# A change to a kernel

A Trainium2 kernel in raw Bass. Each change is traced through the code before it is run; then its result is given, and at the end why.

## The inputs

From the reference program:

~~~python
kernel_name = 'mk_xattn_ffn_d1_seqx_r4_8e2e26'
~~~

The reference program's inputs, by name, type and shape:

~~~text
x: float32 [4, 512, 256]
ctx_768: float32 [4, 512, 192]
L0_xattn_Wq: float32 [256, 256]
L0_xattn_bq: float32 [256]
L0_xattn_Wk: float32 [192, 256]
L0_xattn_bk: float32 [256]
L0_xattn_Wv: float32 [192, 256]
L0_xattn_bv: float32 [256]
L0_ffn_Wr: float32 [8, 256]
L0_ffn_W1: float32 [8, 1024, 256]
L0_ffn_b1: float32 [8, 1024]
L0_ffn_W2: float32 [8, 256, 1024]
L0_ffn_b2: float32 [8, 256]
~~~

## The kernel

This version passes the check below. Parts that the changes do not touch are left out, as marked.

~~~python
import math
from contextlib import ExitStack
import concourse.bass as bass
from concourse import mybir
F32 = mybir.dt.float32
F16 = mybir.dt.float16
BF16 = mybir.dt.bfloat16
I32 = mybir.dt.int32
ALU = mybir.AluOpType
ACT = mybir.ActivationFunctionType
AX = mybir.AxisListType
P = 128
B, LQ, D = 4, 512, 256
LK, TXT = 512, 192
E, M = 8, 1024
# ... lines 16 to 18 left out
QT = LQ // P
# ... lines 20 to 26 left out
N = NT * P
META = 4
ROW = D + META
TR = 2 * P
REGION = TR + N
# ... lines 32 to 38 left out
FIRST_E = E - 1
MINI = -(-((B - 2) * LQ - FIRST_E * (P - 1)) // P)
EARLY = -(-(2 * (B - 1) * LQ - MINI * P - E * (TR - 1)) // TR)
BLOCKS = (2 * N - MINI * P - EARLY * TR + E * (P - 1)) // P
SINGLES = E - 1
PAIRS = (BLOCKS - SINGLES) // 2
LATE = PAIRS + SINGLES
SLOTS = EARLY + LATE + MINI
FIRST_LATE = MINI + EARLY
SEG = 2 * E
XB = 2
MB = 6
WARM = 14
def expert_tiles():
# ... lines 53 to 55 left out
    first = list(range(EARLY + LATE, SLOTS))
    return first + pairs[:alone] + [s for both in zip(pairs[alone:-1], singles) for s in both] + pairs[-1:]
TILES = expert_tiles()
NTILES = len(TILES)
LAST = NTILES - 1
def is_pair(t):
    return TILES[t] < EARLY + PAIRS
def halves(t):
    return 2 if is_pair(t) else 1
def width(t):
    return P * halves(t)
# ... lines 67 to 90 left out
def build(nc, x, ctxT, WqT, bq, WkT, WvB, WrT, W1T, b1, W2T, b2, rows, out):
    uses = projection_order()
    with ExitStack() as ctx:
        def psum(name, shape, dt=F32):
            return ctx.enter_context(nc.psum_tensor(name, shape, dt))
        def sem(name):
            return ctx.enter_context(nc.semaphore(name))
# ... lines 98 to 104 left out
        before = sb("before", [P, P], BF16)
# ... lines 106 to 134 left out
        row_of = sb("row_of", [P, SLOTS], I32)
# ... lines 136 to 170 left out
        gates = sb("gates", [P, 4, 2])
        attn = ExitStack()
        def sa(name, shape, dt=F32):
            return sb(name, shape, dt, attn)
        staged = sa("staged", [P, RING, DC * M])
        qT = sa("qT", [P, DC, LQ])
        v_sb = sa("v_sb", [P, KT, D])
        probs = sa("probs", [P, 2, LK])
        probsT = sa("probsT", [P, 2, KT, P])
        bq_sb = sa("bq_sb", [P, DC])
        qb_sb = sa("qb_sb", [P, 2])
        b1q = sa("b1q", [P, E, MC])
        negmax = sa("negmax", [P, NT])
        rowsum = sa("rowsum", [P, NT])
        rowinv = sa("rowinv", [P, NT])
        ctx_sb = [w[:, e, :].bitcast(F32).rearrange("p (c n) -> p c n", c=2) for w, e in ((w1h, E - 2), (w2l, E - 1))]
        x_sb = [x_own[:]] + [w[:, e, :].bitcast(F32).rearrange("p (q d) -> p q d", q=QT) for w, e in ((w2h, E - 2), (w1h, E - 1))]
        stages = [staged[:, k, :] for k in range(RING)]
        stages.append(w2l[:, E - 3:E - 1, :].rearrange("p a n -> p (a n)").bitcast(F32))
        xn = w2h[:, E - 1, :].bitcast(F32).rearrange("p (q d) -> p q d", q=QT)
        wqT_sb = w1h[:, E - 1, 0:M].bitcast(F32).rearrange("p (c n) -> p c n", c=DC)
        wkT_sb = w1h[:, E - 1, M:2 * M].bitcast(F32).rearrange("p (c n) -> p c n", c=DC)
        wv_sb = w1l[:, E - 1, 0:M].bitcast(F32).rearrange("p (c n) -> p c n", c=2)
        a_sb = w1l[:, E - 1, M:2 * M].bitcast(F32).rearrange("p (c n) -> p c n", c=DC)
        attn.close()
        moe = ExitStack()
        def sm(name, shape, dt=F32):
            return sb(name, shape, dt, moe)
        gh = sm("gh", [P, 2, MC, TR], F16)
        b2_sb = sm("b2_sb", [P, E, D])
        y1 = sm("y1", [P, 2, D])
        y2 = sm("y2", [P, 2, 2, D])
        late_hot = sm("late_hot", [P, LATE, SEG])
        unused = sm("unused", [P, DC * M - 6 * D - LATE * SEG])
        g = sm("g", [P, MC, TR])
        xT = sm("xT", [P, XB, 2 * DC, TR], F16)
        gl = sm("gl", [P, 2, MC, TR], F16)
        late_row, late_end = (sm(name, [P, LATE, SEG]) for name in ("late_row", "late_end"))
        moe.close()
        proj = [psum(f"proj{i}", [P, 512]) for i in range(2)]
        s_ps = [psum(f"s_ps{i}", [P, 512]) for i in range(2)]
        t_ps = [psum(f"t_ps{i}", [P, 512]) for i in range(2)]
        o_ps = [psum(f"o_ps{i}", [P, 512]) for i in range(2)]
        h_ps = [s_ps[0], s_ps[1], t_ps[0], t_ps[1]]
        y_ps = o_ps
        wqk_in = sem("wqk_in")
        wv_in = sem("wv_in")
        ones_row = sem("ones_row")
        wr_in = sem("wr_in")
        b_in = sem("b_in")
        x_in = [sem(f"x_in{i}") for i in range(XBUF)]
        ctx_in = [sem(f"ctx_in{i}") for i in range(2)]
        b2_in = sem("b2_in")
        prep = sem("prep")
        busy_set = sem("busy_set")
        consts = sem("consts")
        qb_ready = sem("qb_ready")
        b1q_ready = sem("b1q_ready")
        proj_full = sem("proj_full")
        proj_free = [sem(f"proj_free{i}") for i in range(2)]
        stats1_ready = sem("stats1_ready")
        stats2_ready = sem("stats2_ready")
        ln_var = sem("ln_var")
        ln_rstd = sem("ln_rstd")
        xn_ready = sem("xn_ready")
        ln2_var = sem("ln2_var")
        ln2_rstd = sem("ln2_rstd")
        xn2_ready = sem("xn2_ready")
        s_full = sem("s_full")
        max_ready = sem("max_ready")
        p_ready = sem("p_ready")
        t_full = sem("t_full")
        pt_ready = sem("pt_ready")
        inv_ready = sem("inv_ready")
        o_full = sem("o_full")
        x2_ready = sem("x2_ready")
        gap_ready = sem("gap_ready")
        ratio_ready = sem("ratio_ready")
        row_split = sem("row_split")
        pads_set = sem("pads_set")
# ... lines 251 to 256 stand in the diff
        down_ready = sem("down_ready")
        high_ready = sem("high_ready")
        low_ready = sem("low_ready")
        chain = sem("chain")
        tables_ready = sem("tables_ready")
        spare_set = sem("spare_set")
        stored = sem("stored")
        added = sem("added")
        xt_in = [sem(f"xt_in{i}") for i in range(XB)]
        meta_in = [sem(f"meta_in{i}") for i in range(MB)]
        h_full = sem("h_full")
        g_ready = sem("g_ready")
        gs_ready = sem("gs_ready")
        y_full = sem("y_full")
        y_ready = sem("y_ready")
        g_high = sem("g_high")
        y_biased = sem("y_biased")
        gated = sem("gated")
        warmed = sem("warmed")
        def bank_of(*use):
            return proj[uses[use] % 2]
        def unit_tiles(u):
            e = u // 2
            return (w1h[:, e, :], w1l[:, e, :]) if u % 2 == 0 else (w2h[:, e, :], w2l[:, e, :])
        def rows_in(t):
            return 16 * (t // XB + 1)
        def metas_in(t):
            return 16 * (t // MB + 1)
        def split_of(t, m):
            return GROUPS[t] + m // chunks(t) + 1
        block = ctx.enter_context(nc.Block())
        @block.sync
        def _(sp):
            def load_unit(u):
                earlier = [k for k in range(u) if STAGE[k] == STAGE[u]]
                if earlier:
                    sp.wait_ge(low_ready, earlier[-1] + 1)
                src = W1T[u // 2] if u % 2 == 0 else W2T[u // 2]
                c = DC if u % 2 == 0 else MC
                sp.dma_start(stages[STAGE[u]].rearrange("p (c n) -> p c n", c=c),
                             src.rearrange("(c p) n -> p c n", p=P)).then_inc(staged_in[STAGE[u]], 16)
            def load_ctx(b):
                if b >= 2:
                    sp.wait_ge(s_full, QT * (b - 1))
                sp.dma_start(ctx_sb[b % 2][:, 0, :], ctxT[b, 0:P, :]).then_inc(ctx_in[b % 2], 16)
                sp.dma_start(ctx_sb[b % 2][0:TXT2, 1, :], ctxT[b, P:TXT, :]).then_inc(ctx_in[b % 2], 16)
            def load_x(b):
                if b >= XBUF:
                    sp.wait_ge(xn2_ready, b - XBUF + 1)
                    sp.wait_ge(stored, 16 * (b - XBUF + 1))
                sp.dma_start(x_sb[b % XBUF], x[b].rearrange("(t p) d -> p t d", p=P)).then_inc(x_in[b % XBUF], 16)
            load_x(0)
            sp.dma_start(wqT_sb[:, :, 0:D], WqT.rearrange("(c p) n -> p c n", p=P)).then_inc(wqk_in, 16)
            sp.dma_start(wkT_sb[:, :, 0:FEAT], WkT.rearrange("(c p) n -> p c n", p=P)).then_inc(wqk_in, 16)
            load_ctx(0)
            sp.dma_start(wv_sb[:, 0, :], WvB[0:P, :]).then_inc(wv_in, 16)
            sp.dma_start(wv_sb[0:FEAT - P, 1, :], WvB[P:FEAT, :]).then_inc(wv_in, 16)
            load_unit(0)
            load_unit(1)
            load_x(1)
            sp.dma_start(wr_sb[:], WrT.rearrange("(c p) n -> p c n", p=P)).then_inc(wr_in, 16)
            load_unit(2)
            load_unit(3)
            load_ctx(1)
            load_unit(4)
            sp.wait_ge(proj_full, uses["qb", 0, 0] + 1)
            load_x(2)
            for u in range(5, UNITS):
                load_unit(u)
                if u == 6:
                    load_ctx(2)
                if u == 8:
# ... lines 329 to 341 stand in the diff
                             rows[bass.ds(first, wide), D:ROW].rearrange("(h p) d -> p h d", p=P)).then_inc(meta_in[t % MB], 16)
            sp.wait_ge(tables_ready, 1)
            sp.wait_ge(pads_set, 16 * E)
            for i in range(4):
                sp.wait_ge(sent[i], 16 * QT)
            sp.wait_ge(s_full, QT * B)
# ... lines 348 to 362 stand in the diff
            sp.wait_ge(spare_set, 16)
            sp.wait_ge(stored, 16 * B)
            sp.wait_ge(added, 16 * BEFORE[NTILES])
        @block.gpsimd
        def _(pool):
            nc.gpsimd.memset(busy[:], 1.0).then_inc(busy_set, 1)
            nc.gpsimd.memset(ident[:], 0.0).then_inc(prep, 1)
            nc.gpsimd.memset(ones[:], 1.0).then_inc(prep, 1)
            nc.gpsimd.memset(send[0][:], 0.0).then_inc(prep, 1)
            nc.gpsimd.memset(ones32[:], 1.0)
            nc.gpsimd.memset(half[:], -0.5)
            nc.gpsimd.memset(euler[:], math.e)
            nc.gpsimd.memset(none[:], 0.0)
            nc.gpsimd.memset(again[:], 0.0)
            nc.gpsimd.memset(sq[:], 0.0)
            nc.gpsimd.memset(warm[:], 0.0)
            nc.gpsimd.memset(slot_min[:, PAIRS:LATE], float(PAIRS))
            nc.gpsimd.memset(slot_wide[:, 0:PAIRS], float(TR))
            nc.gpsimd.memset(slot_wide[:, PAIRS:LATE], float(P))
            exact = dict(allow_small_or_imprecise_dtypes=True)
            nc.gpsimd.iota(spare[:], pattern=[[P, 2]], base=N, channel_multiplier=1).then_inc(prep, 1)
            pool.wait_ge(prep, 4)
            nc.gpsimd.tensor_copy(send[0][:, 0:2, ROW - 1:ROW].bitcast(I32),
                                  spare[:].unsqueeze(2)).then_inc(prep, 1)
            nc.gpsimd.affine_select(out=ident[:], in_=ident[:], compare_op=ALU.not_equal, fill=1.0, base=0,
                                    pattern=[[-1, P]], channel_multiplier=1)
            nc.gpsimd.affine_select(out=before[:], in_=ones[:], compare_op=ALU.is_gt, fill=0.0, base=0,
                                    pattern=[[1, P]], channel_multiplier=-1)
            nc.gpsimd.iota(rank8[:], pattern=[[0, QT], [-1, E]], base=E, channel_multiplier=0, **exact)
            nc.gpsimd.iota(token[:], pattern=[[P, NT]], base=0, channel_multiplier=1)
            nc.gpsimd.iota(slot_no[:], pattern=[[1, EARLY]], base=0, channel_multiplier=0, **exact)
            nc.gpsimd.iota(slot_row[:], pattern=[[TR, EARLY]], base=0, channel_multiplier=0, **exact)
            nc.gpsimd.iota(slot_min[:, 0:PAIRS], pattern=[[1, PAIRS]], base=0, channel_multiplier=0, **exact)
            nc.gpsimd.iota(slot_add[:], pattern=[[1, LATE]], base=0, channel_multiplier=0, **exact)
            nc.gpsimd.iota(expert_no[:], pattern=[[1, E]], base=0, channel_multiplier=0, **exact)
            nc.gpsimd.iota(seg_no[:], pattern=[[1, SEG]], base=0, channel_multiplier=0, **exact)
            nc.gpsimd.iota(lane[:], pattern=[[P, 2]], base=0, channel_multiplier=1, **exact)
            nc.gpsimd.iota(base[:], pattern=[[REGION, E]], base=TR, channel_multiplier=0, **exact).then_inc(consts, 1)
            pool.wait_ge(consts, 1)
            def rsqrt(which, b, var, done):
                pool.wait_ge(var, b + 1)
                nc.gpsimd.tensor_tensor(rstd[:, which, b * QT:(b + 1) * QT], vare[:, which, b * QT:(b + 1) * QT],
                                        half[:, b * QT:(b + 1) * QT], ALU.pow).then_inc(done, 1)
            def second_over_first(b):
                pool.wait_ge(gap_ready, b + 1)
                nc.gpsimd.tensor_tensor(ratio[:], euler[:], gap[:], ALU.pow).then_inc(ratio_ready, 1)
            def send_rows(b, k, tiles=range(QT), paced=False):
# ... lines 410 to 419 stand in the diff
            for b in range(B):
                last = b == B - 1
                if not last:
                    rsqrt(0, b + 1, ln_var, ln_rstd)
                if not b:
                    pool.wait_ge(prep, 5)
                    for e in range(E):
                        pool.dma_start(rows[e * REGION:e * REGION + TR, :].rearrange("(h p) d -> p h d", p=P),
                                       send[0][:, 0:2, :]).then_inc(pads_set, 16)
                    pool.dma_start(out[N:N + TR, :].rearrange("(h p) d -> p h d", p=P),
                                   send[0][:, 0:2, 0:D]).then_inc(spare_set, 16)
                if b:
                    second_over_first(b - 1)
                    send_rows(b - 1, 0, paced=last)
                if not last:
                    rsqrt(1, b, ln2_var, ln2_rstd)
                    if b:
                        send_rows(b - 1, 1)
            send_rows(B - 2, 1, range(0, 2), paced=True)
            rsqrt(1, B - 1, ln2_var, ln2_rstd)
            send_rows(B - 2, 1, range(2, QT), paced=True)
            def scatter(t):
                for r in range(halves(t)):
                    pool.wait_ge(y_ready, BEFORE[t] + r + 1)
                    if r == 0:
                        pool.wait_ge(added, 16 * (BEFORE[t] + r))
                    pool.indirect_dma_start(out=out, out_offset=bass.IndirectOffsetOnAxis(
                                                ap=xm[:, t % MB, r, META - 1:META].bitcast(I32), axis=0),
                                            in_=y2[:, t % 2, r, :], in_offset=None, compute_op=ALU.add).then_inc(added, 16)
            second_over_first(B - 1)
            pool.wait_ge(stored, 16 * (B - 1))
            pool.wait_ge(spare_set, 16)
            scatter(0)
            send_rows(B - 1, 0, range(0, 2), paced=True)
            scatter(1)
            send_rows(B - 1, 0, range(2, QT), paced=True)
            send_rows(B - 1, 1, range(0, 2), paced=True)
            scatter(2)
            send_rows(B - 1, 1, range(2, QT), paced=True)
            for t in range(3, FIRST_LATE):
                scatter(t)
            pool.wait_ge(stored, 16 * B)
            for t in range(FIRST_LATE, NTILES):
                scatter(t)
        @block.tensor
        def _(pe):
            pe.wait_ge(busy_set, 1)
            for k in range(WARM):
                nc.tensor.matmul(o_ps[0][:], busy[:, 0:P], busy[:], start=True, stop=True)
            def begin(use):
                n = uses[use]
                if n >= 2:
                    pe.wait_ge(proj_free[n % 2], n // 2)
                return proj[n % 2]
            def taken(use):
                pe.wait_ge(proj_free[uses[use] % 2], uses[use] // 2 + 1)
            def fold():
                pe.wait_ge(wqk_in, 32)
                for c in range(DC):
                    bank = begin(("a", 0, c))
                    for k in range(DC):
                        i = nc.tensor.matmul(bank[:, 0:FEAT], wqT_sb[:, k, c * P:(c + 1) * P], wkT_sb[:, k, 0:FEAT],
                                             start=(k == 0), stop=(k == DC - 1))
                    i.then_inc(proj_full, 1)
                pe.wait_ge(b_in, 32)
                bank = begin(("qb", 0, 0))
                for c in range(2):
                    for k in range(DC):
                        i = nc.tensor.matmul(bank[0:PART[c], c:c + 1], wkT_sb[:, k, c * P:c * P + PART[c]], bq_sb[:, k:k + 1],
                                             start=(k == 0), stop=(k == DC - 1))
                i.then_inc(proj_full, 1)
            def values(b, chunks=range(KT)):
                if b == 0:
                    pe.wait_ge(wv_in, 32)
                    pe.wait_ge(ones_row, 2)
                pe.wait_ge(ctx_in[b % 2], 32 * (b // 2 + 1))
                for k in chunks:
                    bank = begin(("v", b, k))
                    for t in range(2):
                        i = nc.tensor.matmul(bank[:, 0:D], ctx_sb[b % 2][0:PART[t], t, k * P:(k + 1) * P],
# ... lines 500 to 567 left out
            def ranks(b):
# ... lines 569 to 572 left out
                nc.tensor.matmul(bank[:, 0:n], before[:], m, start=True, stop=False, skip_group_check=True)
# ... lines 574 to 639 left out
            def hidden(t, e, piece):
# ... lines 641 to 646 left out
                to = (m % chunks(t)) * width(t)
                for k in range(part * 3, part * 3 + 3):
# ... lines 649 to 651 left out
                    i = nc.tensor.matmul(h_ps[group % 4][:, to:to + width(t)],
                                         w[:, bass.ds(e, 1), at:at + P].rearrange("p a n -> p (a n)"),
                                         xT[:, t % XB, x_at + c, 0:width(t)],
# ... lines 655 to 670 left out
            def expert(t):
                slot = TILES[t]
                if t == 0:
                    pe.wait_ge(tables_ready, 1)
                if t == MINI:
                    pe.wait_ge(tables_ready, 2)
                return pe.value_load(expert_of[0:1, slot:slot + 1], min_val=0, max_val=E - 1)
            def firsts(t, e, s):
                if t == 0:
                    pe.wait_ge(low_ready, 2 * FIRST_E - 1)
                if t == MINI:
# ... lines 682 to 684 left out
            def seconds(t, e, r, s):
                if t == 0:
                    pe.wait_ge(low_ready, 2 * FIRST_E)
                if t == MINI:
# ... lines 689 to 728 left out
            for t in range(MINI, LAST - 1):
# ... lines 730 to 750 left out
        def _(act):
            act.dma_start(bq_sb[:], bq).then_inc(b_in, 16)
            act.dma_start(b1_sb[:], b1).then_inc(b_in, 16)
            def take(use, out_ap, in_ap, bias=None, scale=1.0):
# ... lines 755 to 758 left out
                if bias is None:
# ... lines 760 to 874 left out
            def expert(t):
                slot = TILES[t]
# ... lines 877 to 879 left out
                if t == MINI:
                    act.wait_ge(tables_ready, 2)
                return act.value_load(expert_of[0:1, slot:slot + 1], min_val=0, max_val=E - 1)
            def gelu(t, s, e):
# ... lines 884 to 889 left out
                for m in range(s * chunks(t), (s + 1) * chunks(t)):
                    at = (m % chunks(t)) * width(t)
                    i = nc.scalar.activation(g[:, m, 0:width(t)], h_ps[group % 4][:, at:at + width(t)], ACT.Gelu,
# ... lines 893 to 923 left out
            for t in range(MINI, NTILES):
# ... lines 925 to 930 left out
        def _(dve):
# ... lines 932 to 998 left out
            def rows_high(b):
                dve.wait_ge(xn2_ready, b + 1)
                if b >= 2:
                    for i in range(2):
                        dve.wait_ge(sent[2 * (b % 2) + i], 16 * QT * (b // 2))
# ... lines 1004 to 1060 left out
            def low(u, k):
                dve.wait_ge(high_ready, u + 1)
                hi, lo = unit_tiles(u)
                n = slice(k * M, (k + 1) * M)
                i = nc.vector.scalar_tensor_tensor(out=lo[:, n], in0=stages[STAGE[u]][:, n], scalar=up[:, u, 0:1].bitcast(F32),
                                                   in1=hi[:, n], op0=ALU.mult, op1=ALU.subtract)
                if k:
                    i.then_inc(low_ready, 1)
            def wide(a):
# ... lines 1070 to 1077 left out
            def route_less(b):
                after("top")
                mark("less_top", nc.vector.tensor_tensor(less_top[:], lg[:], wide(top[:]), ALU.subtract))
# ... lines 1081 to 1087 left out
            def route_first_one(b):
                after("first8")
                mark("first_one", nc.vector.tensor_tensor(first_one, rank8[:], wide(extra(b)[:, :, 2]), ALU.is_equal))
# ... lines 1091 to 1097 left out
            def route_second_at(b):
                dve.wait_ge(gap_ready, b + 1)
                mark("second_at", nc.vector.tensor_tensor(second_at[:], others[:], wide(gap[:]), ALU.is_equal))
# ... lines 1101 to 1106 left out
            def route_second_one(b):
                after("second8")
                mark("second_one", nc.vector.tensor_tensor(second_one, rank8[:], wide(second8[:]), ALU.is_equal))
# ... lines 1110 to 1135 left out
            def place_next(b):
# ... lines 1137 to 1139 left out
                ahead = nextrow[:, b, :].unsqueeze(1).to_broadcast([P, QT, E])
                mark("next_at", nc.vector.tensor_tensor(next_at[:], bank[:, 0:QT * E].rearrange("p (q e) -> p q e", e=E),
                                                        ahead, ALU.add))
# ... lines 1143 to 1155 left out
            first = slice(0, FIRST_E)
# ... lines 1157 to 1160 left out
            def first_have():
                counted(B - 3)
                mark("have", nc.vector.tensor_tensor(have[:, first], nextrow[:, B - 2, first], base[:, first], ALU.subtract))
            def first_units():
                after("have")
                mark("whole", nc.vector.tensor_scalar(whole[:, first], have[:, first], P.bit_length() - 1, None,
                                                      ALU.logical_shift_right))
            def first_float():
                after("whole")
                mark("whole_f", nc.vector.tensor_copy(whole_f[:, first], whole[:, first]))
            def first_scan():
                after("whole_f")
                mark("last_whole", nc.vector.tensor_tensor_scan(last_whole[:, first], whole_f[:, first], none[:, first], 0.0,
                                                                ALU.add, ALU.add))
            def first_begin():
                after("last_whole")
                nc.vector.tensor_tensor(early_hot[:, 0:MINI, first], per_slot(slot_no[:, 0:MINI], MINI, FIRST_E),
                                        per_part(last_whole[:, first], MINI, FIRST_E), ALU.is_ge)
                mark("first_whole", nc.vector.tensor_tensor(first_whole[:, first], last_whole[:, first], whole_f[:, first],
                                                            ALU.subtract))
            def first_expert():
                after("first_whole")
                nc.vector.tensor_scalar(left[:, first], first_whole[:, first], -1.0, float(MINI), ALU.mult, ALU.add)
                nc.vector.scalar_tensor_tensor(out=start_row[:, first], in0=first_whole[:, first], scalar=-float(P),
                                               in1=base[:, first], op0=ALU.mult, op1=ALU.add)
                mark("early_expert", nc.vector.tensor_reduce(early_expert[:, 0:MINI], early_hot[:, 0:MINI, first], AX.X, ALU.add))
            def first_hot():
                after("early_expert")
                nc.vector.scalar_tensor_tensor(out=took[:, first], in0=left[:, first], scalar=0.0, in1=whole_f[:, first],
                                               op0=ALU.max, op1=ALU.min)
                nc.vector.tensor_copy(expert_of[:, first_slots], early_expert[:, 0:MINI])
                nc.vector.tensor_scalar(rank_of[:, first_slots], early_expert[:, 0:MINI], -1.0, float(E), ALU.mult, ALU.add)
                mark("early_hot", nc.vector.tensor_tensor(early_hot[:, 0:MINI, first],
                                                          per_slot(early_expert[:, 0:MINI], MINI, FIRST_E),
                                                          per_part(expert_no[:, first], MINI, FIRST_E), ALU.is_equal))
            def first_rows():
                after("early_hot")
                nc.vector.scalar_tensor_tensor(out=rest2[:, first], in0=took[:, first], scalar=float(P), in1=base[:, first],
                                               op0=ALU.mult, op1=ALU.add)
                mark("early_row", nc.vector.tensor_tensor(early_row[:, 0:MINI, first], early_hot[:, 0:MINI, first],
                                                          per_part(start_row[:, first], MINI, FIRST_E), ALU.mult))
            def first_at_row():
                after("early_row")
                mark("early_at", nc.vector.tensor_reduce(early_at[:, 0:MINI], early_row[:, 0:MINI, first], AX.X, ALU.add))
            def first_done():
                after("early_at")
                nc.vector.scalar_tensor_tensor(out=row_of[:, first_slots], in0=slot_no[:, 0:MINI], scalar=float(P),
                                               in1=early_at[:, 0:MINI], op0=ALU.mult, op1=ALU.add).then_inc(tables_ready, 1)
# ... lines 1209 to 1245 left out
            def early_done():
                after("early_at")
                nc.vector.tensor_tensor(row_of[:, 0:EARLY], early_at[:], slot_row[:], ALU.add).then_inc(tables_ready, 1)
# ... lines 1249 to 1271 left out
            def late_rows():
                end = nextrow[:, B, :]
                nc.vector.tensor_copy(seg_end[:].rearrange("p (k e) -> p k e", k=2), per_part(end, 2, E))
                link(nc.vector.tensor_tensor(late_hot[:], per_slot(late_seg[:], LATE, SEG), per_part(seg_no[:], LATE, SEG), ALU.is_equal))
                nc.vector.tensor_tensor(late_row[:], late_hot[:], per_part(seg_row[:], LATE, SEG), ALU.mult)
                link(nc.vector.tensor_tensor(late_end[:], late_hot[:], per_part(seg_end[:], LATE, SEG), ALU.mult))
                nc.vector.tensor_reduce(late_at[:], late_row[:], AX.X, ALU.add)
                link(nc.vector.tensor_reduce(late_stop[:], late_end[:], AX.X, ALU.add))
                nc.vector.scalar_tensor_tensor(out=late_offset[:], in0=late_pos[:], scalar=float(P), in1=late_at[:],
                                               op0=ALU.mult, op1=ALU.add)
                link(nc.vector.tensor_tensor(late_stop[:], late_stop[:], slot_wide[:], ALU.subtract))
                nc.vector.tensor_scalar(late_back[:], late_seg[:], float(E), -float(E), ALU.is_ge, ALU.mult)
                link(nc.vector.tensor_tensor(late_start[:], late_offset[:], late_stop[:], ALU.min))
                link(nc.vector.tensor_tensor(late_expert[:], late_seg[:], late_back[:], ALU.add))
                nc.vector.tensor_copy(expert_of[:, EARLY:EARLY + LATE], late_expert[:])
                nc.vector.tensor_scalar(rank_of[:, EARLY:EARLY + LATE], late_expert[:], -1.0, float(E), ALU.mult, ALU.add)
                nc.vector.tensor_tensor(again[:, EARLY:EARLY + LATE], late_offset[:], late_start[:], ALU.subtract)
                nc.vector.tensor_copy(row_of[:, EARLY:EARLY + LATE], late_start[:]).then_inc(tables_ready, 1)
# ... lines 1290 to 1325 left out
            low(0, 0)
            low(0, 1)
            residual(0, 1)
            low(1, 0)
# ... lines 1330 to 1333 left out
            low(1, 1)
# ... lines 1335 to 1339 left out
            low(2, 0)
            low(2, 1)
            ln2_apply(0)
            for b in range(1, B - 1):
                u = QT * b
                row_max(b, 0)
                low(u - 1, 0)
# ... lines 1347 to 1360 left out
                low(u - 1, 1)
# ... lines 1362 to 1370 left out
                low(u, 0)
# ... lines 1372 to 1376 left out
                low(u, 1)
# ... lines 1378 to 1383 left out
                low(u + 1, 0)
# ... lines 1385 to 1387 left out
                low(u + 1, 1)
# ... lines 1389 to 1404 left out
                low(u + 2, 0)
                low(u + 2, 1)
                ln2_apply(b)
            def split(t, s, e):
# ... lines 1409 to 1411 left out
                m, n = slice(s * chunks(t), (s + 1) * chunks(t)), slice(0, width(t))
# ... lines 1413 to 1417 left out
            def gate(t):
                dve.wait_ge(meta_in[t % MB], metas_in(t))
                slot, n = TILES[t], slice(0, halves(t))
                rank = rank_of[:, slot:slot + 1]
                first, second, choice = (xm[:, t % MB, n, c] for c in range(3))
                nc.vector.scalar_tensor_tensor(out=gates[:, 0, n], in0=choice, scalar=rank, in1=first,
# ... lines 1424 to 1427 left out
                nc.vector.scalar_tensor_tensor(out=gates[:, 3, n], in0=lane[:, n], scalar=again[:, slot:slot + 1],
# ... lines 1429 to 1445 left out
            def expert(t):
                slot = TILES[t]
                if t == 0:
                    dve.wait_ge(tables_ready, 1)
                if t == MINI:
                    dve.wait_ge(tables_ready, 2)
                return dve.value_load(expert_of[0:1, slot:slot + 1], min_val=0, max_val=E - 1)
            b = B - 1
            u = QT * b
            first_have()
            row_max(b, 0)
            first_units()
            row_max(b, 1)
            first_float()
            low(u - 1, 0)
            low(u - 1, 1)
            first_scan()
            scale_bounds(2 * b)
            row_max(b, 2)
            first_begin()
            rows_high(b - 1)
            first_expert()
            route_top(b - 1)
            scale_power(2 * b)
            first_hot()
            route_less(b - 1)
            scale_up(2 * b)
            route_first_at(b - 1)
            route_first8(b - 1)
            rows_low(b - 1)
            first_rows()
            route_first_one(b - 1)
            invert(b, 0)
            first_at_row()
            route_others(b - 1)
            row_max(b, 3)
            route_gap(b - 1)
            invert(b, 1)
            route_second_at(b - 1)
            first_done()
            route_second_rank(b - 1)
            residual(b, 0)
            route_second8(b - 1)
            invert(b, 2)
            route_second_one(b - 1)
            route_chosen(b - 1)
            gate_sum(b - 1)
            low(u, 0)
            gate_first(b - 1)
            place_next(b - 1)
            gate_second(b - 1)
            place_picks(b - 1)
            residual(b, 1)
            place_sums(b - 1)
            scale_bounds(2 * b + 1)
            ln2_moment(b, 0)
            scale_power(2 * b + 1)
            early_have()
            scale_up(2 * b + 1)
            scales_down()
            early_units()
            low(u, 1)
            residual(b, 2)
            early_float()
            ln2_moment(b, 1)
            early_scan()
            ln2_moment(b, 2)
            low(u + 1, 0)
            invert(b, 3)
            early_begin()
            residual(b, 3)
            early_experts()
            ln2_moment(b, 3)
            early_hots()
            low(u + 1, 1)
            early_rows()
            aggregate(1, b)
            e0 = expert(0)
            add_eps(1, b)
            split(0, 0, e0)
# ... lines 1526 to 1534 stand in the diff
            split(1, 0, e1)
            rows_low(b)
            gate(0)
            split(1, 1, e1)
            route_top(b)
            low(u + 3, 0)
            route_less(b)
            route_first_at(b)
            route_first8(b)
            e2 = expert(2)
            route_first_one(b)
            route_others(b)
            route_gap(b)
            route_second_at(b)
            route_second_rank(b)
            route_second8(b)
            route_second_one(b)
            route_chosen(b)
            low(u + 3, 1)
            gate_sum(b)
            result(0, 0, e0)
            place_next(b)
            split(2, 0, e2)
            gate_first(b)
            place_picks(b)
            gate_second(b)
            place_sums(b)
            split(2, 1, e2)
            split(2, 2, e2)
            split(2, 3, e2)
            gate(1)
            result(1, 0, e1)
            before, now = e1, e2
# ... lines 1568 to 1575 stand in the diff
                for s in range(groups(t + 1)):
                    split(t + 1, s, then)
                gate(t)
                if is_pair(t):
# ... lines 1580 to 1585 stand in the diff
            split(LAST, 0, then)
            split(LAST, 1, then)
            gate(LAST - 1)
            result(LAST - 1, 0, now)
            split(LAST, 2, then)
            split(LAST, 3, then)
            gate(LAST)
            result(LAST, 0, then)
            result(LAST, 1, then)
def kernel(x, ctx_768, L0_xattn_Wq, L0_xattn_bq, L0_xattn_Wk, L0_xattn_bk, L0_xattn_Wv, L0_xattn_bv,
           L0_ffn_Wr, L0_ffn_W1, L0_ffn_b1, L0_ffn_W2, L0_ffn_b2):
    import numpy as np
    from concourse import bacc
    from concourse.bass_utils import run_bass_kernel_spmd
    def lay(a, *axes):
        a = np.asarray(a)
        return np.ascontiguousarray(a.transpose(*axes) if axes else a)
    arrays = {
        "x": lay(x),
        "ctxT": lay(ctx_768, 0, 2, 1),
        "WqT": lay(L0_xattn_Wq, 1, 0),
        "bq": lay(np.asarray(L0_xattn_bq).reshape(DC, P), 1, 0),
        "WkT": lay(np.concatenate([np.asarray(L0_xattn_Wk), np.asarray(L0_xattn_bk)[None]]), 1, 0),
        "WvB": lay(np.concatenate([np.asarray(L0_xattn_Wv), np.asarray(L0_xattn_bv)[None]])),
        "WrT": lay(L0_ffn_Wr, 1, 0),
        "W1T": lay(L0_ffn_W1, 0, 2, 1),
        "b1": lay(np.asarray(L0_ffn_b1).reshape(E, MC, P), 2, 0, 1),
        "W2T": lay(L0_ffn_W2, 0, 2, 1),
        "b2": lay(L0_ffn_b2),
    }
    nc = bacc.Bacc("TRN2", target_bir_lowering=False, num_devices=1)
    args = [nc.dram_tensor(n, a.shape, mybir.dt.from_np(a.dtype), kind="ExternalInput").ap() for n, a in arrays.items()]
    out = nc.dram_tensor("out", (N + TR, D), F32, kind="ExternalOutput").ap()
    rows = nc.dram_tensor("rows", (E * REGION, ROW), F32).ap()
    build(nc, *args, rows, out)
    r = run_bass_kernel_spmd(nc, [arrays], core_ids=[0])
    return r.results[0]["out"][:N].reshape(B, LQ, D)
~~~

## The check

Each version is built for the chip and then run in the instruction-level simulator with its race detector on. The run must end, and the outputs must be finite and agree with the reference within bounds. A version can fail by a data race, a semaphore race, a deadlock, NaN or inf, wrong values, a read of memory that it has not written, or a refusal by the build. The simulator fills memory that was never written with NaN and refuses most reads of bytes that still belong to an earlier tile.

## Change 1, to the kernel above

~~~diff
--- before.py
+++ after.py
@@ -251,6 +251,7 @@
         chosen_ready = sem("chosen_ready")
         gate_ready = sem("gate_ready")
         sent = [sem(f"sent{i}") for i in range(4)]
+        third = [sem(f"third{i}") for i in range(3)]
         staged_in = [sem(f"staged_in{i}") for i in range(RING + 1)]
         squared = sem("squared")
         scale_ready = sem("scale_ready")
@@ -329,13 +330,16 @@
                     load_x(3)
                 if u == 10:
                     load_ctx(3)
-            def load_rows(t):
+            def first_row(t):
+                return sp.value_load(row_of[0:1, TILES[t]:TILES[t] + 1], min_val=0, max_val=E * REGION - width(t))
+            def load_rows(t, first=None):
                 if t >= XB:
                     sp.wait_ge(h_full, GROUPS[t - XB + 1])
                 if t >= MB:
                     sp.wait_ge(added, 16 * BEFORE[t - MB + 1])
-                slot, wide = TILES[t], width(t)
-                first = sp.value_load(row_of[0:1, slot:slot + 1], min_val=0, max_val=E * REGION - wide)
+                wide = width(t)
+                if first is None:
+                    first = first_row(t)
                 sp.dma_start_transpose(xT[:, t % XB, :, 0:wide],
                                        rows[bass.ds(first, wide), 0:D].bitcast(F16)).then_inc(xt_in[t % XB], 16)
                 sp.dma_start(xm[:, t % MB, 0:halves(t), :],
@@ -348,15 +352,16 @@
             load_rows(0)
             load_rows(1)
             sp.wait_ge(tables_ready, 2)
-            for i in range(2):
-                sp.wait_ge(sent[i], 16 * QT * 2)
-            load_rows(MINI)
+            first = first_row(MINI)
+            for i in range(3):
+                sp.wait_ge(third[i], 16 * len(range(i, 2 * QT, 3)))
+            load_rows(MINI, first)
             sp.wait_ge(low_ready, UNITS - 1)
             sp.dma_start(b2_sb[:], b2.partition_broadcast(P)).then_inc(b2_in, 16)
             for t in range(MINI + 1, FIRST_LATE):
                 load_rows(t)
             sp.wait_ge(tables_ready, 3)
-            for i in range(4):
+            for i in range(2, 4):
                 sp.wait_ge(sent[i], 16 * QT * 2)
             for t in range(FIRST_LATE, NTILES):
                 load_rows(t)
@@ -410,10 +415,12 @@
                 pool.wait_ge(gate_ready, b + 1)
                 pool.wait_ge(row_split, 2 * (b + 1))
                 for q in tiles:
-                    landing = sent[2 * (b % 2) + q % 2]
-                    ahead = (k * QT + q) // 2
+                    if b == 2:
+                        landing, ahead, before = third[(k * QT + q) % 3], (k * QT + q) // 3, 0
+                    else:
+                        landing, ahead, before = sent[2 * (b % 2) + q % 2], (k * QT + q) // 2, QT * (b // 2)
                     if paced and ahead:
-                        pool.wait_ge(landing, 16 * (QT * (b // 2) + ahead))
+                        pool.wait_ge(landing, 16 * (before + ahead))
                     pool.indirect_dma_start(out=rows, out_offset=bass.IndirectOffsetOnAxis(ap=place[:, b, k, q:q + 1], axis=0),
                                             in_=send[b % 2][:, q, :], in_offset=None).then_inc(landing, 16)
             rsqrt(0, 0, ln_var, ln_rstd)
@@ -1526,9 +1533,9 @@
             scales_undo()
             split(0, 1, e0)
             early_ats()
-            low(u + 2, 0)
             early_done()
             ln2_apply(b)
+            low(u + 2, 0)
             low(u + 2, 1)
             e1 = expert(1)
             rows_high(b)
@@ -1568,8 +1575,6 @@
             for t in range(MINI, LAST - 1):
                 if t > MINI:
                     result(t - 1, halves(t - 1) - 1, before)
-                if t == MINI + 1:
-                    late_rows()
                 if t + 1 == FIRST_LATE:
                     dve.wait_ge(tables_ready, 3)
                 then = expert(t + 1)
@@ -1580,6 +1585,8 @@
                     result(t, 0, now)
                 if t == MINI:
                     late_table()
+                if t == MINI + 1:
+                    late_rows()
                 before, now = now, then
             result(LAST - 2, halves(LAST - 2) - 1, before)
             then = expert(LAST)
~~~

### Trace

1. The hunks in order:
   - `third`: three new semaphores.
   - SP `first_row`/`load_rows(t, first=None)`: the `value_load` of `row_of` is split out.
   - SP before tile MINI: the load is hoisted above the waits. `sent[0..1] >= 16*QT*2` becomes waits on `third[0..2]`, and the last loop covers only `sent[2..3]`.
   - Pool `send_rows`: batch 2 uses `third`, with the new name `before`.
   - DVE: `low(u + 2, 0)` moves after `early_done()` and `ln2_apply(b)`.
   - DVE loop: `late_rows()` moves from the head to the tail of iteration MINI+1.

2. Constants. N = 2048, E = 8, QT = 4, FIRST_E = 7. MINI = ceil((1024-889)/128) = 2. EARLY = ceil((3072-256-2040)/256) = 4. FIRST_LATE = 6. BLOCKS = 3832 // 128 = 29, SINGLES = 7, PAIRS = 11, LATE = 18, NTILES = 24.

3. Counts on `third`. Batch 2 issues j = k*4+q = 0..7, landing on j % 3. `third[0]` gets j = 0, 3, 6 (48), `third[1]` gets 1, 4, 7 (48), `third[2]` gets 2, 5 (32). SP waits for `16 * len(range(i, 8, 3))`, which is 48, 48 and 32. These totals are exact and reachable. No other printed line increments `third`.

4. Pacing: can two DMAs in flight fill one wait? Every batch 2 call is paced: `send_rows(b - 1, 0, paced=last)` at b = 3, then the two `send_rows(B - 2, 1, ..., paced=True)`. At j = 3 the pool waits `third[0] >= 16`, at j = 4 `third[1] >= 16`, and at j = 7 `third[1] >= 32`. Each wait equals everything issued so far on that semaphore, so at most one DMA is in flight per semaphore. The Trainium skill's DMA page warns that two DMAs sharing a semaphore can fill an intermediate wait. That cannot happen here.

5. What remains on `sent`. Batch 0 puts 8 sends on `sent[0..1]`, 64 each, and that is now their final total. Batches 1 and 3 put 64 + 64 on `sent[2..3]`. Remaining printed waits:
   - SP first stage: all four at `16 * QT` = 64, reachable.
   - SP late stage: `range(2, 4)` at 128, reachable.
   - DVE `rows_high(2)`: `sent[0..1]` at 64. `rows_high(3)`: `sent[2..3]` at 64. Both reachable.
   - Pool pacing for batch 3: `before = QT * 1 = 4`, so waits run 16*(4+ahead), as before the change.
   
   No printed wait still asks 128 of `sent[0..1]`, so the suspicion of a stale threshold closes. Lines 1004 to 1060 are left out; nothing printed points to a wait there.

6. Does the reuse of `send[0]` or the read of `rows` lose an order? Batch 2 overwrites `send[0]` after `sent[0..1] >= 64`, which now means exactly batch 0. Nothing after batch 2 rewrites `send[0]`. Tile 2's load comes after `third` reaches its totals (batch 2 landed) and after `sent` at 64 (batches 0 and 1 landed). Tiles 6 and later wait additionally for batch 3. The same producers are covered as before.

7. Names. `before` in `send_rows` is assigned there, so it is local to that function. The pool body's `before[:]` in `affine_select`, and the PE's in `ranks`, still see the SBUF tensor, and both are outside `send_rows`. Batch 3 and batches 0 and 1 take the else branch, which assigns all three names. In `load_rows`, `slot` is gone, and its remaining lines use only `wide`, `first` and `t`.

8. Hoisted load. `first_row(MINI)` follows `sp.wait_ge(tables_ready, 2)`. `early_done` writes `row_of[:, 0:EARLY]` and increments that count. Does the tile's slot lie there? `TILES` is `first + pairs...`, and slot 0 is the expected entry, though the definition of `pairs` is left out; the old code read the same column after the same wait. The register is held over `third`, `h_full` and `added` waits, and no other `value_load` falls between. `late_rows` writes columns from EARLY on. It closes.

9. `low(u + 2, 0)`, u = 12, unit 14. It has no increment; only `low(14, 1)` increments `low_ready`, and that one already came after `ln2_apply(b)`. Thus no waiter of another engine sees a changed count or a changed order of increments. It waits `high_ready >= 15`, which the following half also waits for.
   Could `early_done` or `ln2_apply` now depend on it? `early_done` has `after("early_at")`; the printed chain of `ln2_apply` goes through the pool's `ln2_rstd`, which needs nothing from unit 14.

10. Could something overwrite unit 14's inputs or old contents of its output in the longer window? `gh`, `b2_sb` and `y1`/`y2`/`late_hot` overlay the stages. The `b2_sb` load waits `low_ready >= UNITS - 1`, still after both halves. On DVE, `split(0, ...)` stood before the old place too, while `split(1, 0)` and the first `result` stand after the new one. `early_done` writes `row_of`. The output `w1l[:, 7]` held `wv_sb` and `a_sb`, which are only read by attention; a later overwrite is no worse. `low(14,0)` and `low(14,1)` write disjoint halves, so there is no same-engine hazard needing a semaphore.

11. `late_rows` at the tail of t = 3. Does DVE wait for its own later increment? `if t + 1 == FIRST_LATE` fires at t = 5, two iterations later. The work now in front of it, `expert(4)`, `split(4, ...)`, `gate(3)` and, depending on the pair test, `result(3, 0)`, concerns tiles 3 and 4, both before FIRST_LATE. SP issues tiles 3, 4 and 5 before its `tables_ready >= 3`. So `xT` for tile 4 does not need it. Pool scatters tiles below 5 without it.
   The PE loop body, lines 730 to 750, is left out. A cycle through PE would require PE to read the tile 6 expert before the first half of tile 4 or the output of tile 3. SP's depth of two through `h_full, GROUPS[t - XB + 1]` ties tile 6 to completed hidden work of tile 4, and DVE itself asks for tile 6 at t = 5. Nothing printed shows such a lookahead.

12. Data of `late_rows`. It reads `late_seg` and other results of `late_table()`, which still precedes it by an iteration, and `nextrow[:, B, :]` from batch 3. Its scratch `late_hot`, `late_row`, `late_end` has separate space from `y1`, `y2`, `g` and `gl`. Its writes to `expert_of`, `rank_of`, `again` and `row_of` are in late columns; `gate(3)` to `gate(5)` use early columns. First late use by `expert(6)` is behind `tables_ready >= 3`. The `link` and `mark` calls move with the code in builder order, so their counts follow.

13. Space and legality. Three more semaphores join roughly a hundred printed ones, against the 256 on the core, of which some are reserved. No new tensor or engine operand appears.

14. The riskiest access is SP's read of `rows` for tile 2 under the new semaphores. It is closed by `sp.wait_ge(third[i], 16 * len(range(i, 2 * QT, 3)))`, whose totals match the eight sends. The unseen PE loop leaves a small doubt about the later `late_rows`. The forecast is that the version passes.

Verdict before the run: it passes the check (chance of passing: 88 in 100).

### Result

The version passed the check. It also gave the right result on a Trainium2 chip.

## Why change 1 passed

A near version failed with a semaphore race:

~~~text
SemaphoreRace: Pool (I-798) waits for semaphore $141 sent0 >= 80, which can be met by Pool (I-789) (incremented it to 80) and also by Pool (I-795) (incremented it to 96): on hardware the wait may pass after either.
~~~

From that version to this one:

~~~diff
--- before.py
+++ after.py
@@ -252,4 +252,5 @@
         gate_ready = sem("gate_ready")
         sent = [sem(f"sent{i}") for i in range(4)]
+        third = [sem(f"third{i}") for i in range(3)]
         staged_in = [sem(f"staged_in{i}") for i in range(RING + 1)]
         squared = sem("squared")
@@ -353,6 +354,6 @@
             sp.wait_ge(tables_ready, 2)
             first = first_row(MINI)
-            for i in range(2):
-                sp.wait_ge(sent[i], 16 * QT * 2)
+            for i in range(3):
+                sp.wait_ge(third[i], 16 * len(range(i, 2 * QT, 3)))
             load_rows(MINI, first)
             sp.wait_ge(low_ready, UNITS - 1)
@@ -361,5 +362,5 @@
                 load_rows(t)
             sp.wait_ge(tables_ready, 3)
-            for i in range(4):
+            for i in range(2, 4):
                 sp.wait_ge(sent[i], 16 * QT * 2)
             for t in range(FIRST_LATE, NTILES):
@@ -415,8 +416,10 @@
                 pool.wait_ge(row_split, 2 * (b + 1))
                 for q in tiles:
-                    landing = sent[2 * (b % 2) + q % 2]
-                    ahead = k * QT + q - 3
-                    if paced and ahead >= 0:
-                        pool.wait_ge(sent[2 * (b % 2) + ahead % 2], 16 * (QT * (b // 2) + ahead // 2 + 1))
+                    if b == 2:
+                        landing, ahead, before = third[(k * QT + q) % 3], (k * QT + q) // 3, 0
+                    else:
+                        landing, ahead, before = sent[2 * (b % 2) + q % 2], (k * QT + q) // 2, QT * (b // 2)
+                    if paced and ahead:
+                        pool.wait_ge(landing, 16 * (before + ahead))
                     pool.indirect_dma_start(out=rows, out_offset=bass.IndirectOffsetOnAxis(ap=place[:, b, k, q:q + 1], axis=0),
                                             in_=send[b % 2][:, q, :], in_offset=None).then_inc(landing, 16)
@@ -1531,7 +1534,7 @@
             split(0, 1, e0)
             early_ats()
-            low(u + 2, 0)
             early_done()
             ln2_apply(b)
+            low(u + 2, 0)
             low(u + 2, 1)
             e1 = expert(1)
~~~

The riskiest place is the pacing of batch 2 in `send_rows`. Number its sends j = `k * QT + q`, 0 to 7.

In the near version send 3 had `ahead` = 0 and waited `sent[0]` >= 16*(4+0+1) = 80. Batch 0 had left `sent[0]` at 64. Sends 0 and 2 both land there and were both issued, so the count goes to 80 and 96. That is the message's pair: the wait is I-798, and the increments are I-789 and I-795. A look-back of three sends over two semaphores leaves two sends in flight on one of them.

Here `third[(k * QT + q) % 3]` makes the look-back equal the number of semaphores. Send 3 waits `third[0]` >= 16 with only send 0 issued on it, send 4 waits `third[1]` >= 16, and send 7 waits `third[1]` >= 32. `pool.wait_ge(landing, 16 * (before + ahead))` always asks for everything issued on that semaphore.

The kernel before the change was safe with two semaphores and a look-back of two. Batch 3 still does that.

The rule is in the message: a wait must not be one that different increments, with no order between them, can meet. The Trainium skill's DMA page supports it: engine completions of two DMAs sharing a semaphore can fill an intermediate count. SP's totals 48, 48 and 32 match the eight sends.

The trace in hindsight. The forecast was right. Step 4 decided it: every batch 2 call is paced, and each wait equals all issued on its semaphore. Step 3's totals recount to 48, 48 and 32; step 5's stale-threshold check holds too.

One detail of step 8 is false: the register is not held over an `added` wait, because `if t >= MB:` does not hold for tile MINI (t = 2, MB = 6). The step's conclusion does not rest on it.

Step 8 rests on the left-out definition of `pairs` for the slot of tile MINI. Step 11 rests on the left-out PE loop, and step 13's "roughly a hundred" is too high: the printed list has 69 semaphores besides the `XBUF` of `x_in` and the `RING + 1` of `staged_in`, whose sizes are not printed. Its conclusion stands. The pass settles step 11's doubt in the simulator: the later `late_rows()` causes no deadlock. The chip run gave the right result.

To carry over. When the look-back of paced DMAs is lengthened, check that it does not exceed the number of landing semaphores, so that each intermediate wait asks for every increment already issued on its semaphore, or else that each increment a wait leaves out is ordered after those it counts.
